# A change to a kernel

A Trainium2 kernel in raw Bass. Each change is traced through the code before it is run; then its result is given, and at the end why.

## The inputs

From the reference program:

~~~python
kernel_name = 'mk_gps_d2_gnn_r8_309ef2'
~~~

The reference program's inputs, by name, type and shape:

~~~text
x: float32 [1250, 1024]
src: int32 [20000]
dst: int32 [20000]
edge_type_2: int32 [20000]
L0_gnn_W: float32 [1024, 1024]
L0_gnn_b: float32 [1024]
L0_mix_W_qkv: float32 [1024, 3072]
L0_mix_gamma: float32 [1024]
L0_mix_beta: float32 [1024]
L0_mix_W_out: float32 [1024, 1024]
L0_mix_b_out: float32 [1024]
L0_ffn_w_gate: int32 [384, 1024]
L0_ffn_w_up: int32 [384, 1024]
L0_ffn_w_down: int32 [1024, 384]
L1_gnn_ln_weight: float32 [1024]
L1_gnn_W_rel: float32 [2, 1024, 286]
L1_gnn_W_root: float32 [1024, 286]
L1_gnn_conv_bias: float32 [286]
L1_gnn_wo_weight: float32 [286, 1024]
L1_mix_w_qkv: float32 [3072, 1024]
L1_mix_w_out: float32 [1024, 1024]
L1_mix_b_out: float32 [1024]
L1_ffn_Wg: float32 [1024, 8]
L1_ffn_W1: float32 [8, 1024, 256]
L1_ffn_b1: float32 [8, 256]
L1_ffn_W2: float32 [8, 256, 1024]
L1_ffn_b2: float32 [8, 1024]
~~~

## The kernel

This version passes the check below. Parts that the changes do not touch are left out, as marked.

~~~python
from contextlib import ExitStack
import numpy as np
import concourse.bass as bass
from concourse import mybir
F32 = mybir.dt.float32
F16 = mybir.dt.float16
I16 = mybir.dt.int16
I32 = mybir.dt.int32
U32 = mybir.dt.uint32
ALU = mybir.AluOpType
ACT = mybir.ActivationFunctionType
AX = mybir.AxisListType
NODES, DIM, EDGES = 1250, 1024, 20000
TN, NT = 128, 10
NP = TN * NT
LAST = NODES - TN * (NT - 1)
KD = DIM // 128
HEADS, DH = 16, 64
PAIRS = HEADS // 2
CH = ((0, 512), (512, 512), (1024, NODES - 1024))
HID = 384
FF, FFP = 286, 288
YOFF = (0, 128, FFP - 128)
NREL = 2
NE, HE = 8, 256
SS, BS = 2.0**8, 2.0**4
MT, MC = (2 * NODES + NE + NE * 127) // 128, 28
BLOCK = (3, 4, 5, 6, 0, 1, 2, 7)
PIECE, PIECES = 512, NE * 4096 // 512
# ... lines 30 to 36 left out
XS, WS, QS, VS, OS0 = 2.0**10, 2.0**8, 2.0**3, 2.0**6, 2.0**6
PS = QS * QS * DH**0.5
OS1, GS, AS, HS, YS = 2.0**4, 2.0**6, 2.0**6, 2.0**4, 2.0**4
SLOTS = [("mix0_qkv", 3 * PAIRS // 2), ("gnn0", 4), ("mix0_out", 4), ("ffn_up", 3), ("ffn_down", 1),
         ("gnn1", 3), ("gnn1_out", 1), ("mix1_qkv", PAIRS), ("mix1_out", 4)]
ATT = 6 + 6 * NT
TILES = [("mix0", PAIRS * ATT + PAIRS // 2 * NT), ("gnn0", 4 * NT), ("mix0_out", 4 * NT), ("agg0", 2 * NT), ("ffn_up", 18),
# ... lines 44 to 46 left out
TURNS = [("ln0", NT), ("lnO", NT), ("agg0", 2 * NT), ("ln1", NT), ("ln2", NT), ("gnn1", NT), ("tO", NT), ("ln3", NT)]
def firsts(table):
    at, out = 0, {}
# ... lines 50 to 53 left out
SLOT0, TILE0, TURN0 = firsts(SLOTS), firsts(TILES), firsts(TURNS)
# ... lines 55 to 58 left out
        self.eng, self.sem, self.base, self.local, self.reg, self.per = eng, sem, 0, 0, None, 0
# ... lines 60 to 62 left out
    def link(self, ins):
        ins.then_inc(self.sem, 1)
        self.local += 1
        self.eng.wait_ge(self.sem, self.value())
# ... lines 67 to 74 left out
def build_program(nc, A, out):
    with ExitStack() as ctx:
# ... lines 77 to 92 left out
        def sem(name):
            return ctx.enter_context(nc.semaphore(name))
        SCR, S1 = 40960, 10240
# ... lines 96 to 101 left out
        R0, R2, R1 = part(0, SCR + 10240), part(SCR + 10240, 40960), part(SCR + 51200, 40960)
        WR = region("WR", 12288 + 4 * 6144)
        SR = region("SR", S1 + 29000)
# ... lines 105 to 109 left out
        wst, wsti = WR(0, F32, 3072), WR(0, I32, 3072)
        wh = [WR(12288 + 12288 * s, F16, 3072) for s in range(2)]
        wl = [WR(12288 + 12288 * s + 6144, F16, 3072) for s in range(2)]
# ... lines 113 to 155 left out
        Hl = [SR(S1 + 5760, F16, NT, FFP, parts=TN), R0(SCR, F16, NT, FFP, parts=TN)]
# ... lines 157 to 161 left out
        yTh, yTl = R2(12032, F16, 3, NP), R2(19712, F16, 3, NP)
        cbias = R2(30720, F32, FF, parts=TN)
        qf = [SR(S1 + 5120 * s, F32, NP) for s in range(2)]
# ... lines 165 to 173 stand in the diff
        gs = [SR(S1 + 20480 + 320 * j, F32, NT, NE, parts=TN) for j in range(8)]
        g1 = [SR(S1 + 23040 + 40 * j, F32, NT, parts=TN) for j in range(4)]
        wg_f = SR(S1 + 23200, F32, KD, NE)
        wg_h, wg_l = SR(S1 + 23456, F16, KD, NE), SR(S1 + 23584, F16, KD, NE)
        b2s, b1s = SR(S1 + 23712, F16, DIM), SR(S1 + 25760, F16, HE)
        hT = [SR(S1 + 26272 + 1024 * s, F16, 2, 2, 128) for s in range(2)]
        ident_h = SR(S1 + 28320, F16, 128)
        cf = SR(S1 + 28576, F32, 86)
        node_id, node_ok, node_far = cf[:, 0:10], cf[:, 10:20], cf[:, 20:40]
        row_q, row_e, block_step, iota_tf, gid = cf[:, 40:41], cf[:, 41:42], cf[:, 42:50], cf[:, 50:78], cf[:, 78:86]
        c16 = SR(4096, F16, 432)
        iota_q, before, ones_h, iota_t, ids_h = (c16[:, 0:128], c16[:, 128:256], c16[:, 256:384], c16[:, 384:412],
                                                 c16[:, 412:432])
# ... lines 187 to 196 left out
        til, upto, first_t, first_s = (SR(1840 + 32 * j, F32, NE) for j in range(4))
# ... lines 198 to 200 left out
        tile_e, tile_b = SR(2272, F32, MC, NE), SR(3168, F32, MC, NE)
        blk_f, exp_f, spare_q, id_f = (SR(5120 + 112 * j, F32, MC) for j in range(4))
        blk_i, idx = SR(5568, I32, MC), SR(5680, U32, MC)
# ... lines 204 to 210 stand in the diff
        hr = [WR(34816 + 1024 * j, F16, 2, HE) for j in range(2)]
        WB = RB(2048, F16, NE, 8192)
        ident = sb("ident", [128, 128], F32)
# ... lines 214 to 220 left out
        units = sb("units", [128, 4], F32)
# ... lines 222 to 232 left out
        ps = ctx.enter_context(nc.psum_tensor("ps", [128, 4, 512], F32))
        pt = ctx.enter_context(nc.psum_tensor("pt", [128, 2, 2, 512], F32))
        pth = [pt[:, s, :, :].rearrange("p b c -> p (b c)").bitcast(F16).rearrange("p (b k n) -> p b k n", b=2, k=KD)
# ... lines 236 to 241 left out
        rows_d = nc.dram_tensor("rows_split", (NP, 2 * DIM), F16, kind="Internal").ap()
        moe_d = nc.dram_tensor("moe_split", (NE, 128, 8192), F16, kind="Internal").ap()
# ... lines 244 to 249 left out
        mm_done = sem("mm_done")
        evac = sem("evac")
# ... lines 252 to 260 left out
        turn_done = sem("turn_done")
# ... lines 262 to 300 left out
        pw_loaded = [sem("pw_loaded0"), sem("pw_loaded1")]
        pw_split, pw_saved = sem("pw_split"), [sem("pw_saved0"), sem("pw_saved1")]
        xr_hi, xr_ready, xr_saved = sem("xr_hi"), sem("xr_ready"), [sem("xr_saved0"), sem("xr_saved1")]
        sel_ready, pos_done, free_ready, fill_done = (sem("sel_ready"), sem("pos_done"), sem("free_ready"),
                                                      sem("fill_done"))
# ... lines 306 to 312 stand in the diff
        y_made, y_out = sem("y_made"), [sem("y_out0"), sem("y_out1")]
        summed = [sem("summed0"), sem("summed1")]
        stored = sem("stored")
        block = ctx.enter_context(nc.Block())
        def load(eng, n, dst, src):
            if not isinstance(n, int) or n > 0:
                eng.wait_ge(w_split, n)
            eng.dma_start(dst, src).then_inc(w_loaded, 16)
        def rows_of(i):
            return TN if i < NT - 1 else LAST
        def one(ap):
            return ap.rearrange("a p n -> p (a n)")
# ... lines 325 to 352 left out
        def norm_scale(pool, ch, stage, i):
            pool.wait_ge(mv_ready, NORM0[stage] + i + 1)
            at = slice(i, i + 1)
# ... lines 356 to 358 left out
            nc.gpsimd.tensor_tensor(nbias[:, at], negm[:, at], rstd[:, at], ALU.mult).then_inc(st_ready, 1)
        def turn_lows(dve, stage, i, s, hi, lo, scale):
            dve.wait_ge(turn_hi, i + (H0[stage] + 1))
            nc.vector.scalar_tensor_tensor(nodes_of(lo, i), turn_view(s), scale, nodes_of(hi, i),
                                           ALU.mult, ALU.subtract).then_inc(turn_lo, 1)
        def norm_dve(dve, ch, stage, hi, lo, scale, src=X):
# ... lines 365 to 373 left out
        def copy_one(act, stage, i, hi, scale):
            act.wait_ge(turn_done, TURN0[stage] + i + 1)
# ... lines 376 to 383 left out
        def turn8(s, src=None):
# ... lines 385 to 387 left out
            t.then_inc(turn_done, 1)
        def wait_ring(pe, T):
            if not isinstance(T, int) or T >= 4:
                pe.wait_ge(evac, T - 3)
        def three(o, terms):
            n, first = len(terms), None
            for k, (ah, al, bh, bl) in enumerate(terms):
                m = nc.tensor.matmul(o, ah, bh, start=(k == 0), stop=False)
                first = first or m
                nc.tensor.matmul(o, ah, bl, start=False, stop=False)
                m = nc.tensor.matmul(o, al, bh, start=False, stop=(k == n - 1))
            return first, m
        def gemm_nodes(pe, n, T, b, s, xh, xl, nk, width, chunks, kparts=None, tiles=range(NT)):
# ... lines 401 to 403 left out
            for i in tiles:
                for c in range(chunks):
                    t = i * chunks + c
                    wait_ring(pe, T + t)
                    cols, at = slice(c * width, (c + 1) * width), slice(i * TN, (i + 1) * TN)
# ... lines 409 to 413 left out
                    m.then_inc(mm_done, 1)
        def unit(pe, n, t, o, xh, xl, i):
            pe.wait_ge(w_split, n + 1)
            Wh, Wl = (w[n % 2][:, 0:2048].rearrange("p (k n) -> p k n", k=KD) for w in (wh, wl))
            at = slice(i * TN, (i + 1) * TN)
# ... lines 419 to 421 left out
            m.then_inc(mm_done, 1)
# ... lines 423 to 428 left out
        def gemm_features(pe, T, b, Wh, Wl, xh, xl, begin=False):
            for c, (off, w) in enumerate(CH):
# ... lines 431 to 435 left out
                m.then_inc(mm_done, 1)
# ... lines 437 to 441 left out
        def add_to_x(dve, T, b, i, cols, scale):
            dve.wait_ge(mm_done, T + 1)
# ... lines 444 to 454 left out
        def v0_pe_one(pe, d, T, i):
# ... lines 456 to 459 left out
            at = slice(i * TN, (i + 1) * TN)
# ... lines 461 to 508 left out
        def qk0_dve_one(dve, T, t):
# ... lines 510 to 512 left out
            nc.vector.scalar_tensor_tensor(scr[2 * j + 1][:, off:off + w], ps[:, (T + t) % 4, 0:w],
                                           QS / (XS * WS), scr[2 * j][:, off:off + w],
                                           ALU.mult, ALU.subtract).then_inc(evac, 1)
# ... lines 516 to 532 left out
        def attn_pe(pe, p, T, s):
            units = [(g, kb) for g in range(6) for kb in range(NT)]
            V, v0 = values_of(p)
            def score(u):
# ... lines 537 to 543 left out
                nc.tensor.matmul(o, keys, Qst[s][h][1][:, off:off + w],
                                 start=False, stop=True).then_inc(mm_done, 1)
# ... lines 546 to 567 left out
        def fold_pe(pe, p, h):
# ... lines 569 to 571 left out
            for i in range(NT):
                o, at = pt[0:TN, 1, i // 5, i % 5 * DH:(i % 5 + 1) * DH], slice(i * TN, (i + 1) * TN)
# ... lines 574 to 576 left out
        def attn_act(act, p, T, s):
            for u in range(60):
# ... lines 579 to 581 left out
                act.wait_ge(mm_done, T + (u + 1))
# ... lines 583 to 601 left out
        def acc_dve(dve, p, g):
# ... lines 603 to 605 left out
            nc.vector.scalar_tensor_tensor(otl[h][:, off:off + w], pt[:, 0, g % 2, 0:w], 1.0 / (PS * VS),
                                           oth[h][:, off:off + w], ALU.mult, ALU.subtract).then_inc(acc_out, 1)
# ... lines 608 to 612 left out
        def attn_dve(dve, p, T, s):
            for u in range(6 * NT):
                w, r = CH[GROUPS[u // NT][1]][1], rows_of(u % NT)
                dve.wait_ge(hi_done, T + (u + 1))
                nc.vector.scalar_tensor_tensor(Pl[u % 4][0:r, 0:w], ps[0:r, (T + u) % 4, 0:w], 0.0, Ph[u % 4][0:r, 0:w],
                                               ALU.max, ALU.subtract).then_inc(evac, 1)
# ... lines 619 to 632 left out
        def pairs1(eng, first, second, chain=None, per=0):
# ... lines 634 to 642 left out
            if chain:
                chain.leave(PAIRS // 2 - 1)
            p = PAIRS - 2
# ... lines 646 to 651 stand in the diff
                    w = CH[t][1]
                    view = lambda a, w=w: a[:, 0:w]
                else:
# ... lines 655 to 658 left out
        def _(pe):
# ... lines 660 to 703 left out
            def turn(i):
                s = i % 2
                pe.wait_ge(z_ready, Z0["agg0"] + i + 1)
                for a in range(2):
# ... lines 708 to 712 left out
                    t.then_inc(turn_done, 1)
            def gather(i, c):
                s, T = i % 2, T0 + 2 * i + c
                if c == 0:
                    pe.wait_ge(at_lo, i + 1)
                wait_ring(pe, T)
                _, m = three(ps[0:TN, T % 4, :],
                             [(ATh[s][:, k], ATl[s][:, k], G0[:, 0, k, c * 512:(c + 1) * 512],
                               G0[:, 1, k, c * 512:(c + 1) * 512]) for k in range(NT)])
                m.then_inc(mm_done, 1)
# ... lines 723 to 727 left out
            def ffn_up(u, h):
# ... lines 729 to 739 left out
                m.then_inc(mm_done, 1)
# ... lines 741 to 783 left out
            with pe.Fori(0, NT // 2) as q:
                for r in range(NREL):
                    pe.wait_ge(c_lo, q * 2 + (r + 1))
                    for l in range(2):
                        t = 3 * NT + 2 * r + l
                        wait_ring(pe, q * 4 + (T0 + t))
                        at = slice(l * TN, (l + 1) * TN)
                        _, m = three(ps[0:TN, (T0 + t) % 4, 0:FFP],
                                     [(Bh[r][:, k, at], Bl[r][:, k, at], Hh[r][:, k], Hl[r][:, k])
                                      for k in range(NT)])
                        m.then_inc(mm_done, 1)
            pe.wait_ge(y_done, 1)
            r0 = TURN0["gnn1"]
            for i in range(NT):
# ... lines 798 to 801 left out
                t.then_inc(turn_done, 1)
# ... lines 803 to 806 left out
            def qkv1(p, T, b, s):
                pe.wait_ge(w_split, p + (SLOT0["mix1_qkv"] + 1))
# ... lines 809 to 811 left out
                for i in range(NT):
                    wait_ring(pe, T + (3 + i))
                    at = slice(i * TN, (i + 1) * TN)
                    _, m = three(ps[0:TN, (b + 3 + i) % 4, 0:256],
                                 [(XTh[:, k, at], XTl[:, k, at], W[0][:, k, 128:384], W[1][:, k, 128:384])
                                  for k in range(KD)])
                    m.then_inc(mm_done, 1)
            def attend1(p, T, b, s):
# ... lines 820 to 825 left out
                for a in range(5):
# ... lines 827 to 831 left out
                    m.then_inc(mm_done, 1)
# ... lines 833 to 850 left out
                pe.wait_ge(turn_lo, r0 + i + 1)
                out1(0, i)
            for c in (1, 2):
                for i in range(NT):
                    out1(c, i)
            def gate(i):
                pe.wait_ge(turn_lo, r3 + i + 1)
                _, m = three(ps[0:TN, 0, 256 + i * NE:256 + (i + 1) * NE],
                             [(XM[i % 3][0][:, k], XM[i % 3][1][:, k], wg_h[:, k], wg_l[:, k]) for k in range(KD)])
                m.then_inc(gate_done, 1)
            for i in range(NT):
# ... lines 862 to 875 stand in the diff
            nc.tensor.matmul(ps[:, 1, 0:W], before, sel.rearrange("p i e -> p (i e)"), start=True, stop=False)
            for j in range(NT):
                m = nc.tensor.matmul(ps[:, 1, (j + 1) * NE:W].rearrange("p (i e) -> p i e", e=NE), ones_h,
                                     sel[:, j:j + 1].to_broadcast([128, NT - j, NE]), start=False, stop=(j == NT - 1))
# ... lines 880 to 884 left out
            for j in range(2 * NT):
                nc.tensor.matmul(ps[:, 2, 0:3 * MC], hotA[:, j], valB[:, j].rearrange("p a t -> p (a t)"),
                                 start=(j == 0), stop=False)
            pe.wait_ge(hotf_ready, 1)
            for j in range(2 * NE):
                m = nc.tensor.matmul(ps[:, 2, 0:MC], hotF[:, j], valF[:, j // NE, j % NE],
# ... lines 891 to 903 stand in the diff
            def up(t, e):
                pe.wait_ge(blk_loaded[min(t, NE - 1)], 16)
# ... lines 906 to 910 left out
                def w(at):
                    return WB[:, bass.ds(e, 1), at:at + HE].rearrange("p a n -> p (a n)")
# ... lines 913 to 930 left out
            def down(t, e, c):
# ... lines 932 to 935 left out
                def w(at):
                    return WB[:, bass.ds(e, 1), at:at + 512].rearrange("p a n -> p (a n)")
                o, h = ps[:, 2 + c, :], hT[t % 2]
                nc.tensor.matmul(o, pick_e[:, 1, t:t + 1].to_broadcast([128, 128]), b2s[:, c * 512:(c + 1) * 512],
                                 start=True, stop=False)
                for k in range(2):
                    hi, lo = 4096 + k * DIM + c * 512, 6144 + k * DIM + c * 512
                    nc.tensor.matmul(o, h[:, 0, k], w(hi), start=False, stop=False)
                    nc.tensor.matmul(o, h[:, 0, k], w(lo), start=False, stop=False)
                    m = nc.tensor.matmul(o, h[:, 1, k], w(hi), start=False, stop=(k == 1))
# ... lines 946 to 952 stand in the diff
            hidden_turn(0)
            for t in range(MT):
# ... lines 955 to 968 stand in the diff
            for i in range(2):
                norm_one(act, "ln0", i)
            for i in range(NT + 3):
                if i < NT:
                    copy_one(act, "ln0", i, XTh, XS)
# ... lines 974 to 989 left out
            for i in range(NT):
                for u in range(4 * i, 4 * i + 4):
                    g_high(u)
                act.wait_ge(turn_done, r0 + i + 1)
# ... lines 994 to 1004 left out
            with act.Fori(0, NT // 2) as j:
                for s in range(2):
                    i = j * 2 + s
                    act.wait_ge(t_ready, i + 1)
                    act.wait_ge(mm_done, i * 2 + (T0 - 2))
# ... lines 1010 to 1016 left out
            for u in range(9):
                T = TILE0["ffn_up"] + 2 * u
                w = CH[UP[u][1]][1]
                act.wait_ge(mm_done, T + 1)
                if u >= 2:
                    act.wait_ge(h_done, u - 1)
                nc.scalar.activation(sg[u % 2][:, 0:w], ps[:, T % 4, 0:w], ACT.Silu,
                                     scale=1.0 / (127.0 * XS)).then_inc(sg_ready, 1)
# ... lines 1025 to 1040 left out
            for r in range(NREL):
                for i in range(NT):
                    T = T0 + r * NT + i
                    act.wait_ge(mm_done, T + 1)
# ... lines 1045 to 1049 left out
            with act.Fori(0, NT // 2) as q:
                for r in range(NREL):
                    act.wait_ge(c_loaded[r], q * 16 + 16)
                    act.wait_ge(mm_done, q * 4 + (TILE0["gnn1"] + 3 * NT + 2 * r - 2))
# ... lines 1054 to 1057 left out
            for i in range(NT):
                act.wait_ge(turn_done, r0 + i + 1)
                nc.scalar.activation(yTh[:, :, i * TN:(i + 1) * TN], turn_view(i % 2, 3), ACT.Copy,
                                     scale=YS).then_inc(turn_hi, 1)
            def soft(T, b, E, s, view):
                e = s
                act.wait_ge(mm_done, T + 1)
                if not isinstance(E, int) or E >= 2:
                    act.wait_ge(k_done, E - 1)
                nc.scalar.activation(view(er[e]), view(ps[:, b % 4, :]), ACT.Relu,
                                     scale=1.0 / (XS * WS)).then_inc(e_relu, 1)
# ... lines 1069 to 1071 left out
            act.wait_ge(evac, TILE0["mix1_out"])
# ... lines 1073 to 1075 left out
            def copy3(i):
                act.wait_ge(turn_done, TURN0["ln3"] + i + 1)
                if i >= 3:
                    act.wait_ge(gate_done, i - 2)
                nc.scalar.activation(XM[i % 3][0].rearrange("p (b k) n -> p b k n", b=2), turn_view(i % 2), ACT.Copy,
                                     scale=XS).then_inc(turn_hi, 1)
            for i in range(NT):
# ... lines 1083 to 1089 left out
                nc.scalar.activation(xr[i % 2][:, 0], z[i % 2][:, 0:DIM], ACT.Copy, scale=XS).then_inc(xr_hi, 1)
# ... lines 1091 to 1093 left out
            nc.scalar.activation(gs[2], gs[1], ACT.Exp).then_inc(g_exp, 1)
            def rows_hi(t):
                act.wait_ge(xt_done, t + 1)
                if t >= 2:
                    act.wait_ge(u_done, t - 1)
                nc.scalar.activation(xT[t % 2][:, 0], pth[t % 2][:, 0], ACT.Copy).then_inc(xt_hi, 1)
            def up_hi(t):
# ... lines 1101 to 1103 left out
                nc.scalar.activation(hr[t % 2][:, 0], ps[:, 0, 0:HE], ACT.Relu, scale=1.0 / (XS * WS)).then_inc(u_hi, 1)
# ... lines 1105 to 1130 left out
        def _(pool):
# ... lines 1132 to 1157 left out
            def split_begin(n, width, scale):
                if not isinstance(n, int) or n >= 2:
                    pool.wait_ge(slot_begun, n)
                if scale == 1.0:
                    pool.wait_ge(w_float, n - SLOT0["ffn_up"] + 1)
# ... lines 1163 to 1173 left out
            def split_low(s, width):
                g.tensor_tensor(wl[s][:, 0:width], wst[:, 0:width], wh[s][:, 0:width], ALU.subtract).then_inc(w_split, 1)
            def split(n, s, width, scale=WS):
                split_begin(n, width, scale)
                if width == KD * FF:
                    split_gain(width)
                if scale != 1.0:
                    split_scale(width)
                split_high(s, width)
                split_low(s, width)
            def split_loop(n0, count, width):
                with pool.Fori(0, count // 2) as j:
                    ch.enter(j, 4)
                    for s in range(2):
                        split(j * 2 + (n0 + s), (n0 + s) % 2, width)
                ch.leave(count // 2)
# ... lines 1190 to 1196 left out
            for i in range(NT):
                norm_scale(pool, ch, "ln0", i)
                if i == 1:
                    split_begin(0, 2048, WS)
                    split_scale(2048)
                if i == 2:
# ... lines 1203 to 1208 stand in the diff
                if n == 2:
                    pool.wait_ge(e_pos, 1)
                    pool.wait_ge(e_clear, 16)
# ... lines 1212 to 1218 stand in the diff
            def gain(i):
                v = z[i % 2][:, 0:DIM]
                pool.wait_ge(z_normed, i + 1)
# ... lines 1222 to 1235 left out
            pool.wait_ge(mm_done, TILE0["mix0_out"])
# ... lines 1237 to 1243 left out
            for i in range(NT):
                pool.wait_ge(at_hi, i + 1)
                g.tensor_tensor(ATl[i % 2], t32, ATh[i % 2], ALU.subtract).then_inc(at_lo, 1)
# ... lines 1247 to 1265 left out
            def residual(i):
                pool.wait_ge(z_ready, Z0["ln2"] + i + 1)
                g.tensor_tensor(X[:, i], X[:, i], z[i % 2][:, 0:DIM], ALU.add).then_inc(zx_added, 1)
# ... lines 1269 to 1283 left out
                    residual(i - 1)
            pool.wait_ge(ms_ready, 1)
            g.tensor_tensor(ssq[:, :], ssq[:, :], halves[:, :], ALU.pow).then_inc(ms_root, 1)
# ... lines 1287 to 1304 stand in the diff
                split(n, n % 2, 2048)
            for i in range(NT):
# ... lines 1307 to 1316 stand in the diff
                    pool.wait_ge(summed[c], 16 * t)
                g.indirect_dma_start(out2, bass.IndirectOffsetOnAxis(idx2[:, c, t:t + 1], 0),
                                     yo[t % 3][:, c * 512:(c + 1) * 512], None,
                                     compute_op=ALU.add).then_inc(summed[c], 16)
# ... lines 1321 to 1333 stand in the diff
        def _(sp):
            for j, n in enumerate(("src", "dst", "edge_type_2")):
                sp.dma_start(ei[:, j], A[n].rearrange("(p t) -> p t", p=EP)).then_inc(e_loaded, 16)
            def x_rows(i):
                return A["x"][i * TN:i * TN + rows_of(i)]
            for i in range(NT):
# ... lines 1340 to 1342 left out
                if i == 1:
                    load(sp, 0, wst[:, 0:2048], A["w_mix0"][0])
# ... lines 1345 to 1350 stand in the diff
                    if n < SLOT0["gnn0"]:
                        load(sp, n, wst[:, 0:2048], A["w_mix0"][n])
# ... lines 1353 to 1358 stand in the diff
            load(sp, 13, wst[:, 0:2048], A["w_gnn0"][1])
            sp.wait_ge(e_moved, 16 * ET)
            sp.dma_start(bias_g, A["L0_gnn_b"].unsqueeze(0).to_broadcast([TN, DIM])).then_inc(gb_loaded, 16)
            sp.wait_ge(b_loaded, 32)
            sp.dma_start(bias_o, A["L0_mix_b_out"].unsqueeze(0).to_broadcast([TN, DIM])).then_inc(b_loaded, 16)
            sp.wait_ge(fold_out, HEADS)
            sp.dma_start(es, edges_d.rearrange("(t p q) c -> p t q c", p=128, q=4)).then_inc(e_back, 16)
            for i in range(NT):
# ... lines 1367 to 1374 left out
                sp.wait_ge(turn_done, TURN0["lnO"] + i + 1)
# ... lines 1376 to 1379 left out
            sp.wait_ge(mm_done, TILE0["agg0"])
# ... lines 1381 to 1390 left out
            sp.wait_ge(mm_done, TILE0["gnn1"])
            sp.dma_start(cbias, A["L1_gnn_conv_bias"].unsqueeze(0).to_broadcast([TN, FF])).then_inc(l_loaded, 16)
            for n in (25, 26):
                load(sp, n, wst[:, 0:KD * FF], A["w_gnn1"][n - SLOT0["gnn1"]])
            sp.wait_ge(w_split, SLOT0["gnn1_out"])
            sp.dma_start(wst, A["w_gnn1_out"]).then_inc(w_loaded, 16)
# ... lines 1397 to 1399 left out
            with sp.Fori(1, 5) as q:
                for r in range(NREL):
# ... lines 1402 to 1430 stand in the diff
                load(sp, n, wst[:, 0:2048], A["w_out1"][n - SLOT0["mix1_out"]])
            sp.wait_ge(turn_done, TURN0["tO"] + NT)
            sp.wait_ge(b2_clear, 1)
            for r in (0, 32):
                sp.dma_start(b2r[r:r + NE], A["L1_ffn_b2"]).then_inc(b2_loaded, 16)
                sp.dma_start(b1r[r:r + NE], A["L1_ffn_b1"]).then_inc(b2_loaded, 16)
            sp.dma_start(wg_f, A["L1_ffn_Wg"].rearrange("(k p) e -> p k e", p=128)).then_inc(gate_w, 16)
            sp.dma_start(cf, A["route_f"]).then_inc(gate_w, 16)
            sp.dma_start(c16, A["route_h"]).then_inc(gate_w, 16)
            def block_load(e):
                sp.dma_start(WB[:, BLOCK[e]], moe_d[e]).then_inc(blk_loaded[e], 16)
            block_load(0)
            block_load(1)
            for i in range(NT):
                sp.wait_ge(evac, TILE0["mix1_out"] + 3 * NT + i + 1)
# ... lines 1446 to 1452 left out
            sp.wait_ge(mm_done, TILE0["mix1_out"] + 4 * NT)
# ... lines 1454 to 1457 left out
            for c in range(2):
                sp.wait_ge(summed[c], 16 * MT)
        @block.vector
        def _(dve):
# ... lines 1462 to 1499 left out
            v.tensor_tensor(small[:, 0, 1:NB], small[:, 1, 1:NB], small[:, 1, 0:NB - 1],
                            ALU.subtract).then_inc(e_total, 1)
# ... lines 1502 to 1526 left out
            def g_sum(u):
                T, cols = T0 + u, slice(u // NT * 256, u // NT * 256 + 256)
                dve.wait_ge(mm_done, T + 1)
# ... lines 1530 to 1533 left out
            def g_low(u):
                dve.wait_ge(evac, T0 + u + 1)
                dve.wait_ge(g_hi, u + 1)
                stt(gstage[u % 4][:, 1], gtmp[u % 2], GS, gstage[u % 4][:, 0], ALU.mult,
                    ALU.subtract).then_inc(g_ready, 1)
# ... lines 1539 to 1686 left out
            v.tensor_scalar(rn[:, 1], ssq[:, :], HS / (XS * WS), None, ALU.mult).then_inc(rn_ready, 1)
# ... lines 1688 to 1693 left out
            for i in range(NT):
                T = T0 + i
                dve.wait_ge(mm_done, T + 1)
                stt(y[:, i, 0:FF], ps[0:TN, T % 4, 0:FF], rn[:, 0, i:i + 1], cbias, ALU.mult,
                    ALU.add).then_inc(evac, 1)
            for r in range(NREL):
                for i in range(NT):
                    T = T0 + (r + 1) * NT + i
                    dve.wait_ge(h_hi, r * NT + i + 1)
                    stt(Hl[r][:, i, 0:FF], ps[0:TN, T % 4, 0:FF], rn[:, 1, i:i + 1], Hh[r][:, i, 0:FF],
                        ALU.mult, ALU.subtract).then_inc(evac, 1)
            dve.wait_ge(evac, T0 + 3 * NT)
            v.engine_nop().then_inc(h_done, 2 * NT)
            def low(u, r):
                dve.wait_ge(c_hi, u + 1)
                v.tensor_tensor(Bl[r], Bi[r], Bh[r], ALU.subtract).then_inc(c_lo, 1)
            def mean_add(q, r, c0):
                for l in range(2):
                    t = 3 * NT + 2 * r + l
                    T, b = q * 4 + (T0 + t), (T0 + t) % 4
                    dve.wait_ge(mm_done, T + 1)
# ... lines 1715 to 1736 left out
            for i in range(NT):
                dve.wait_ge(turn_hi, H0["gnn1"] + i + 1)
                at = slice(i * TN, (i + 1) * TN)
                stt(yTl[:, :, at], turn_view(i % 2, 3), YS, yTh[:, :, at], ALU.mult,
                    ALU.subtract).then_inc(turn_lo, 1)
# ... lines 1742 to 1745 left out
            dve.wait_ge(turn_hi, H0["gnn1"] + NT)
# ... lines 1747 to 1767 left out
            def second1(p, T, b, s):
# ... lines 1769 to 1775 left out
                for a in range(5):
                    dve.wait_ge(mm_done, T + (a + 1))
# ... lines 1778 to 1782 left out
                    v.tensor_tensor(O1[:, 2 * a:2 * a + 2, bass.ds(p * 128, 128)]
                                    .rearrange("p l (h d) -> p l h d", h=2),
                                    o[:, :, 0:128].rearrange("p l (h d) -> p l h d", h=2),
                                    dd.unsqueeze(3).to_broadcast([TN, 2, 2, DH]), ALU.mult).then_inc(evac, 1)
# ... lines 1787 to 1807 left out
            stt(b2s[32:32 + NE], b2r[32:32 + NE], BS, b2s[32:32 + NE], ALU.mult,
                ALU.subtract).then_inc(b2_split, 1)
            dve.wait_ge(gate_w, 48)
            ch.link(v.tensor_scalar(wg_h, wg_f, WS, None, ALU.mult))
            stt(wg_l, wg_f, WS, wg_h, ALU.mult, ALU.subtract).then_inc(gate_split, 1)
            def row_low(i):
                dve.wait_ge(xr_hi, i + 1)
                stt(xr[i % 2][:, 1], z[i % 2][:, 0:DIM], XS, xr[i % 2][:, 0], ALU.mult, ALU.subtract).then_inc(xr_ready, 1)
            def low3(i):
                dve.wait_ge(turn_hi, i + (H0["ln3"] + 1))
                hi, lo = (a.rearrange("p (b k) n -> p b k n", b=2) for a in XM[i % 3])
                stt(lo, turn_view(i % 2), XS, hi, ALU.mult, ALU.subtract).then_inc(turn_lo, 1)
            for k in range(NT):
                out1(3, k)
                dve.wait_ge(evac, TILE0["mix1_out"] + 3 * NT + k + 1)
                norm_stats(ch, k, X[:, k])
                if k >= 2:
                    row_low(k - 2)
                if k >= 4:
# ... lines 1827 to 1831 left out
                low3(k)
            def wide(a):
                return a.unsqueeze(2).to_broadcast([TN, NT, NE])
            revs = gid.unsqueeze(1).to_broadcast([TN, NT, NE])
            dve.wait_ge(gate_done, NT)
            ch.link(v.memset(sel, 0.0))
            ch.link(v.tensor_scalar(gs[0], ps[0:TN, 0, 256:256 + NT * NE].rearrange("p (i e) -> p i e", e=NE),
                                    1.0 / (XS * WS), None, ALU.mult))
            ch.link(v.tensor_reduce(g1[0], gs[0], AX.X, ALU.max))
            v.tensor_tensor(gs[1], gs[0], wide(g1[0]), ALU.subtract).then_inc(g_mask, 1)
            dve.wait_ge(g_exp, 1)
            ch.link(v.tensor_reduce(g1[1], gs[2], AX.X, ALU.add))
            ch.link(v.reciprocal(g1[1], g1[1]))
            ch.link(v.tensor_tensor(gs[3], gs[2], wide(g1[1]), ALU.mult))
            def pick(p, o, top):
                ch.link(v.tensor_reduce(top, p, AX.X, ALU.max))
                ch.link(v.tensor_tensor(gs[4], p, wide(top), ALU.is_equal))
                ch.link(v.tensor_tensor(gs[4], gs[4], revs, ALU.mult))
                ch.link(v.tensor_reduce(g1[0], gs[4], AX.X, ALU.max))
# ... lines 1851 to 1855 left out
            v.tensor_tensor(sel[:, 0:NT], gs[6], gs[7], ALU.add).then_inc(sel_ready, 1)
# ... lines 1857 to 1896 left out
            for j, a in enumerate((ids_h, sv_h, sv_l)):
                m = v.tensor_tensor(valB[:, :, j], eqB, along(a, MC), ALU.mult)
# ... lines 1899 to 1903 left out
            ch.link(v.tensor_scalar(last_t, upto, -1.0, None, ALU.add))
            ch.link(v.tensor_tensor(eqF, each(iota_t, NE), along(last_t, MC), ALU.is_equal))
# ... lines 1906 to 1919 stand in the diff
            v.tensor_scalar(idx2[:, 0], id_f, 2.0, None, ALU.mult)
            v.tensor_scalar(idx2[:, 1], id_f, 2.0, 1.0, ALU.mult, ALU.add)
            ch.link(v.tensor_copy(sc_s, ps[:, 2, MC:2 * MC]))
            ch.link(v.tensor_tensor(sc_s, ps[:, 2, 2 * MC:3 * MC], sc_s, ALU.add))
            v.tensor_scalar(sc, sc_s, 1.0 / (SS * WS), None, ALU.mult).then_inc(sc_ready, 1)
            def rows_lo(t):
                dve.wait_ge(xt_done, t + 1)
                if t >= 2:
                    dve.wait_ge(u_done, t - 1)
                v.tensor_copy(xT[t % 2][:, 1], pth[t % 2][:, 1]).then_inc(xt_lo, 1)
            def up_lo(t):
                dve.wait_ge(u_hi, t + 1)
                ch.link(v.tensor_scalar(hm[t % 2], ps[:, 0, 0:HE], 1.0 / (XS * WS), 0.0, ALU.mult, ALU.max))
                v.tensor_tensor(hr[t % 2][:, 1], hm[t % 2], hr[t % 2][:, 0], ALU.subtract).then_inc(u_lo, 1)
# ... lines 1934 to 1958 left out
def lay_out(inputs):
# ... lines 1960 to 1977 left out
    gate, up = (kp(np.asarray(inputs[n]).T).reshape(128, KD, 3, 128) for n in ("L0_ffn_w_gate", "L0_ffn_w_up"))
# ... lines 1979 to 2006 left out
def kernel(**inputs):
# ... lines 2008 to 2011 left out
    A = {n: nc.dram_tensor(f"in_{n}", v.shape, mybir.dt.from_np(v.dtype), kind="ExternalInput").ap()
# ... lines 2013 to 2017 left out
~~~

## The check

Each version is built for the chip and then run in the instruction-level simulator with its race detector on. The run must end, and the outputs must be finite and agree with the reference within bounds. A version can fail by a data race, a semaphore race, a deadlock, NaN or inf, wrong values, a read of memory that it has not written, or a refusal by the build. The simulator fills memory that was never written with NaN and refuses most reads of bytes that still belong to an earlier tile.

## Change 1, to the kernel above

~~~diff
--- before.py
+++ after.py
@@ -165,9 +165,8 @@
         kf = [SR(S1 + 10240 + 5120 * s, F32, NT, 128, parts=TN) for s in range(2)]
         vf = [SR(S1 + 20480, F32, NT, 129, parts=TN), R0(SCR, F32, NT, 129, parts=TN)]
         er = [SR(2048 * j, F32, 512) for j in range(4)]
-        pst = [SR(S1 + 25640, F32, PIECE), SR(8192, F32, PIECE)]
-        psh = [R0(SCR + 5160 + 2048 * s, F16, PIECE) for s in range(2)]
-        psl = [R0(SCR + 6184 + 2048 * s, F16, PIECE) for s in range(2)]
+        pst = [wst[:, 2048 + PIECE * s:2048 + PIECE * (s + 1)] for s in range(2)]
+        psh, psl = [w[:, 2048:2048 + PIECE] for w in wh], [w[:, 2048:2048 + PIECE] for w in wl]
         XM = [[SR(S1 + 4096 * j + 2048 * h, F16, KD, TN) for h in range(2)] for j in range(3)]
         xr = [SR(S1 + 12288 + 4096 * s, F16, 2, DIM) for s in range(2)]
         b2r, b1r = SR(S1 + 12288, F32, DIM), SR(S1 + 16384, F32, HE)
@@ -204,7 +203,8 @@
         idx2 = SR(5792, U32, 2, MC)
         pick_e = SR(6016, F16, 2, MC)
         sc_s, sc = SR(6128, F32, MC), SR(6240, F32, MC)
-        xg = [WR(4096 * j, F16, 2, DIM) for j in range(3)]
+        xg = [WR(4096 * j, F16, 2, DIM) for j in range(3)] + [SR(S1 + 4096 * j, F16, 2, DIM) for j in range(2)]
+        NG = len(xg)
         yo = [WR(12288 + 4096 * j, F32, DIM) for j in range(3)]
         xT = [WR(24576 + 4096 * j, F16, 2, KD, 128) for j in range(2)]
         hm = [WR(32768 + 1024 * j, F32, HE) for j in range(2)]
@@ -306,7 +306,7 @@
         hot_ready, hotf_ready, route_done = sem("hot_ready"), sem("hotf_ready"), sem("route_done")
         blk_ready, idx_ready, sc_ready = sem("blk_ready"), sem("idx_ready"), sem("sc_ready")
         blk_loaded = [sem(f"blk_loaded{e}") for e in range(NE)]
-        xg_loaded = [sem(f"xg_loaded{j}") for j in range(3)]
+        xg_loaded = [sem(f"xg_loaded{j}") for j in range(NG)]
         xt_done, xt_hi, xt_lo = sem("xt_done"), sem("xt_hi"), sem("xt_lo")
         u_done, u_hi, u_lo = sem("u_done"), sem("u_hi"), sem("u_lo")
         ht_done, ht_hi, ht_lo = sem("ht_done"), sem("ht_hi"), sem("ht_lo")
@@ -646,6 +646,8 @@
             first(p + 1, T0 + 13 + 18 * p, T0 + 13 + 18 * p, 1)
             second(p, T0 + 26 + 18 * p, T0 + 26 + 18 * p, 0)
             second(p + 1, T0 + 13 + 18 * (p + 1), T0 + 13 + 18 * (p + 1), 1)
+        def pieces_of(p):
+            return range((p - 1) * PIECES // (PAIRS - 1), p * PIECES // (PAIRS - 1))
         def soft_tiles(soft, p, T, b, s):
             for t in range(13):
                 if t < 3:
@@ -862,14 +864,15 @@
                 out1(3, i)
                 if i >= 3:
                     turn3(i - 3)
-                if i == 4:
+                if i == 5:
                     pe.wait_ge(gate_split, 1)
-                if i >= 4:
-                    gate(i - 4)
+                if i >= 5:
+                    gate(i - 5)
             for i in range(NT - 3, NT):
                 turn3(i)
-                gate(i - 1)
-            gate(NT - 1)
+                gate(i - 2)
+            for i in (NT - 2, NT - 1):
+                gate(i)
             pe.wait_ge(evac, TILE0["mix1_out"] + 4 * NT)
             pe.wait_ge(sel_ready, 1)
             W = (NT + 1) * NE
@@ -891,13 +894,13 @@
                                      start=False, stop=(j == 2 * NE - 1))
             m.then_inc(route_done, 1)
             def rows_turn(t):
-                pe.wait_ge(xg_loaded[t % 3], 16 * (t // 3) + 16)
+                pe.wait_ge(xg_loaded[t % NG], 16 * (t // NG) + 16)
                 if t >= 2:
                     pe.wait_ge(xt_hi, t - 1)
                     pe.wait_ge(xt_lo, t - 1)
                 for b in range(2):
                     for k in range(KD):
-                        m = nc.tensor.transpose(pth[t % 2][:, b, k], xg[t % 3][:, b, k * 128:(k + 1) * 128], ident_h)
+                        m = nc.tensor.transpose(pth[t % 2][:, b, k], xg[t % NG][:, b, k * 128:(k + 1) * 128], ident_h)
                 m.then_inc(xt_done, 1)
             def block_of(t):
                 return nc.tensor.value_load(blk_i[0:1, t:t + 1], min_val=0, max_val=NE - 1)
@@ -946,7 +949,7 @@
                 m.then_inc(y_made, 1)
             pe.wait_ge(blk_ready, 1)
             pe.wait_ge(b2_split, 1)
-            e = block_of(0)
+            e, e1 = block_of(0), block_of(1)
             rows_turn(0)
             up(0, e)
             rows_turn(1)
@@ -955,14 +958,13 @@
                 if t + 2 < MT:
                     rows_turn(t + 2)
                 if t + 1 < MT:
-                    e1 = block_of(t + 1)
                     up(t + 1, e1)
                 down(t, e, 0)
+                e2 = block_of(t + 2) if t + 2 < MT else None
                 if t + 1 < MT:
                     hidden_turn(t + 1)
                 down(t, e, 1)
-                if t + 1 < MT:
-                    e = e1
+                e, e1 = e1, e2
         @block.scalar
         def _(act):
             T0 = TILE0["mix0"]
@@ -1203,6 +1205,14 @@
                     split_high(0, 2048)
                 if i == 4:
                     split_low(0, 2048)
+            def piece(p):
+                s = p % 2
+                pool.wait_ge(pw_loaded[s], 16 * (p // 2) + 16)
+                ch.link(g.tensor_tensor(pst[s], pst[s], units[:, 2:3].to_broadcast([128, PIECE]), ALU.mult))
+                if p >= 2:
+                    pool.wait_ge(pw_saved[s], 32 * (p // 2))
+                ch.link(g.tensor_tensor(psh[s], pst[s], units[:, 3:4].to_broadcast([128, PIECE]), ALU.mult))
+                g.tensor_tensor(psl[s], pst[s], psh[s], ALU.subtract).then_inc(pw_split, 1)
             split(1, 1, 2048)
             for n in range(2, 12):
                 split(n, n % 2, 2048)
@@ -1212,7 +1222,13 @@
                 for t in range((n - 2) * ET // 10, (n - 1) * ET // 10):
                     g.indirect_dma_start(edges_d, bass.IndirectOffsetOnAxis(pos[:, t:t + 1], 0),
                                          rec[:, t, :], None).then_inc(e_moved, 16)
+                for p in range(1, PAIRS):
+                    if n == (3 * p + 4) // 2:
+                        for k in pieces_of(p):
+                            piece(k)
             split(12, 0, 2048)
+            for k in pieces_of(PAIRS - 1):
+                piece(k)
             pool.wait_ge(b_loaded, 32)
             def scale(i):
                 norm_scale(pool, ch, "lnO", i)
@@ -1287,18 +1303,7 @@
             split(25, 1, KD * FF)
             split(26, 0, KD * FF)
             split(27, 1, 3072)
-            def piece(p):
-                s = p % 2
-                pool.wait_ge(pw_loaded[s], 16 * (p // 2) + 16)
-                ch.link(g.tensor_tensor(pst[s], pst[s], units[:, 2:3].to_broadcast([128, PIECE]), ALU.mult))
-                if p >= 2:
-                    pool.wait_ge(pw_saved[s], 32 * (p // 2))
-                ch.link(g.tensor_tensor(psh[s], pst[s], units[:, 3:4].to_broadcast([128, PIECE]), ALU.mult))
-                g.tensor_tensor(psl[s], pst[s], psh[s], ALU.subtract).then_inc(pw_split, 1)
-            for j in range(PAIRS):
-                split(28 + j, j % 2, 3072)
-                for p in range(j * PIECES // PAIRS, (j + 1) * PIECES // PAIRS):
-                    piece(p)
+            split_loop(28, 8, 3072)
             split(36, 0, 2048)
             add_bias(4, bcast[1])
             for n in (37, 38, 39):
@@ -1307,10 +1312,10 @@
                 norm_scale(pool, ch, "ln3", i)
             out2 = out.rearrange("n (c d) -> (n c) d", c=2)
             def gather(t):
-                if t >= 3:
-                    pool.wait_ge(xt_done, t - 2)
-                g.indirect_dma_start(xg[t % 3].rearrange("p b n -> p (b n)"), None, rows_d,
-                                     bass.IndirectOffsetOnAxis(idx[:, t:t + 1], 0)).then_inc(xg_loaded[t % 3], 16)
+                if t >= NG:
+                    pool.wait_ge(xt_done, t - NG + 1)
+                g.indirect_dma_start(xg[t % NG].rearrange("p b n -> p (b n)"), None, rows_d,
+                                     bass.IndirectOffsetOnAxis(idx[:, t:t + 1], 0)).then_inc(xg_loaded[t % NG], 16)
             def add_rows(t, c):
                 pool.wait_ge(y_out[c], t + 1)
                 if t >= 1:
@@ -1321,13 +1326,13 @@
             pool.wait_ge(idx_ready, 1)
             for s in range(2):
                 pool.wait_ge(xr_saved[s], 16 * (NT // 2))
-            for t in range(3):
+            for t in range(NG - 1):
                 gather(t)
             pool.wait_ge(sc_ready, 1)
             pool.wait_ge(stored, 16 * NT)
             for t in range(MT):
-                if t + 3 < MT:
-                    gather(t + 3)
+                if t + NG - 1 < MT:
+                    gather(t + NG - 1)
                 for c in range(2):
                     add_rows(t, c)
         @block.sync
@@ -1345,6 +1350,14 @@
             sp.dma_start(lnw[:, :], A["ln_weight"]).then_inc(lnw_loaded, 16)
             for n in (1, 2):
                 load(sp, n, wst[:, 0:2048], A["w_mix0"][n])
+            def piece_load(p):
+                sp.dma_start(pst[p % 2], A["w_moe"][p // 4, :, p % 4 * PIECE:(p % 4 + 1) * PIECE]
+                             ).then_inc(pw_loaded[p % 2], 16)
+            def piece_save(p):
+                at = p % 8 // 4 * 4096 + p % 4 * PIECE
+                sp.wait_ge(pw_split, p + 1)
+                sp.dma_start(moe_d[p // 8, :, at:at + PIECE], psh[p % 2]).then_inc(pw_saved[p % 2], 16)
+                sp.dma_start(moe_d[p // 8, :, at + 2048:at + 2048 + PIECE], psl[p % 2]).then_inc(pw_saved[p % 2], 16)
             shuffle(sp, 0, 0)
             for p in range(1, PAIRS):
                 for n in range((3 * p + 3) // 2, (3 * p + 6) // 2):
@@ -1353,6 +1366,15 @@
                     else:
                         load(sp, n, wst[:, 0:2048], A["w_gnn0"][n - SLOT0["gnn0"]])
                 shuffle(sp, p, p % 2)
+                if p == 1:
+                    for k in range(2):
+                        piece_load(k)
+                for k in pieces_of(p):
+                    piece_save(k)
+                    if k + 2 < PIECES:
+                        piece_load(k + 2)
+            for s in range(2):
+                sp.wait_ge(pw_saved[s], 16 * PIECES)
             sp.wait_ge(shuffled, SHUF * PAIRS)
             for j, n in enumerate(("L0_mix_gamma", "L0_mix_beta")):
                 sp.dma_start(bcast[j], A[n].unsqueeze(0).to_broadcast([TN, DIM])).then_inc(b_loaded, 16)
@@ -1402,29 +1424,9 @@
                     sp.wait_ge(c_lo, q * 2 + (r - 1))
                     sp.dma_start(Bi[r], bv[r, bass.ds(q, 1)].rearrange("q p b c -> p (q b) c")
                                  ).then_inc(c_loaded[r], 16)
-            def piece_load(p):
-                sp.dma_start(pst[p % 2], A["w_moe"][p // 4, :, p % 4 * PIECE:(p % 4 + 1) * PIECE]
-                             ).then_inc(pw_loaded[p % 2], 16)
-            def piece_save(p):
-                at = p % 8 // 4 * 4096 + p % 4 * PIECE
-                sp.wait_ge(pw_split, p + 1)
-                sp.dma_start(moe_d[p // 8, :, at:at + PIECE], psh[p % 2]).then_inc(pw_saved[p % 2], 16)
-                sp.dma_start(moe_d[p // 8, :, at + 2048:at + 2048 + PIECE], psl[p % 2]).then_inc(pw_saved[p % 2], 16)
-            load(sp, SLOT0["mix1_qkv"], wst, A["w_mix1"][0])
-            sp.wait_ge(turn_done, TURN0["gnn1"] + NT)
-            for p in range(2):
-                piece_load(p)
-            for j in range(PAIRS):
-                if j + 1 < PAIRS:
-                    load(sp, SLOT0["mix1_qkv"] + j + 1, wst, A["w_mix1"][j + 1])
-                else:
-                    load(sp, SLOT0["mix1_out"], wst[:, 0:2048], A["w_out1"][0])
-                for p in range(j * PIECES // PAIRS, (j + 1) * PIECES // PAIRS):
-                    piece_save(p)
-                    if p + 2 < PIECES:
-                        piece_load(p + 2)
-            for s in range(2):
-                sp.wait_ge(pw_saved[s], 16 * PIECES)
+            with sp.Fori(0, PAIRS) as i:
+                load(sp, i + SLOT0["mix1_qkv"], wst, one(A["w_mix1"][bass.ds(i, 1)]))
+            load(sp, SLOT0["mix1_out"], wst[:, 0:2048], A["w_out1"][0])
             sp.wait_ge(evac, TILE0["mix1_out"])
             sp.dma_start(bcast[1], A["L1_mix_b_out"].unsqueeze(0).to_broadcast([TN, DIM])).then_inc(b_loaded, 16)
             for n in (37, 38, 39):
@@ -1906,14 +1908,14 @@
             for i in range(2):
                 m = v.tensor_scalar(valF[:, i], eqF, node_id[:, i:i + 1], None, ALU.mult)
             m.then_inc(hotf_ready, 1)
+            ch.link(v.tensor_scalar(spare_q, iota_tf, upto[:, NE - 1:NE], row_q, ALU.is_ge, ALU.mult))
+            dve.wait_ge(route_done, 1)
+            ch.link(v.tensor_tensor(id_f, ps[:, 2, 0:MC], spare_q, ALU.add))
+            v.tensor_copy(idx, id_f).then_inc(idx_ready, 1)
             ch.link(v.tensor_tensor(tile_e, along(iota_tf, NE), each(first_t, MC), ALU.is_ge))
             ch.link(v.tensor_tensor(tile_b, tile_e, each(block_step, MC), ALU.mult))
             ch.link(v.tensor_reduce(blk_f, tile_b, AX.X, ALU.add))
             ch.link(v.tensor_reduce(exp_f, tile_e, AX.X, ALU.add))
-            ch.link(v.tensor_scalar(spare_q, iota_tf, upto[:, NE - 1:NE], row_q, ALU.is_ge, ALU.mult))
-            dve.wait_ge(route_done, 1)
-            ch.link(v.tensor_tensor(id_f, ps[:, 2, 0:MC], spare_q, ALU.add))
-            v.tensor_copy(idx, id_f).then_inc(idx_ready, 1)
             v.tensor_copy(blk_i, blk_f)
             v.tensor_scalar(pick_e[:, 0], exp_f, row_e, XS, ALU.is_equal, ALU.mult)
             v.tensor_scalar(pick_e[:, 1], exp_f, row_e, WS / BS, ALU.is_equal, ALU.mult).then_inc(blk_ready, 1)
~~~

### Trace

1. Hunks in order.
- `pst`, `psh`, `psl` move from SR/R0 to columns 2048 and up of `wst`, `wh`, `wl`.
- `xg` gains two buffers at SR S1+0 and S1+4096; NG = 5, with five `xg_loaded` semaphores.
- `pieces_of(p)` is new.
- PE runs `gate` one trip later, as `gate(i - 5)`.
- `rows_turn` uses `t % NG`, and block registers are loaded two ahead.
- Pool does `piece` inside the mix0 splits. Slots 28..35 use `split_loop`, and gathers run NG-1 ahead.
- SP does piece loads and saves in the mix0 loop, and a `Fori` loads `w_mix1`.
- DVE computes `idx` before `tile_e` and `blk_f`.

2. Bytes of the pieces. `wst` is 3072 fp32. `pst[0]` is 2048:2560 and `pst[1]` is 2560:3072. `psh` and `psl` take fp16 columns 2048:2560 of each `wh[s]`, `wl[s]`. Slots 0..12 are split at width 2048, and PE reads `w[n % 2][:, 0:2048]`. The ranges are disjoint. Whether left-out early buffers also lie in these gaps of WR is not shown.

3. Piece counts. PIECES = 8*4096/512 = 64. `pieces_of(1)` = 0..8, `pieces_of(2)` = 9..17, `pieces_of(7)` = 54..63, so all 64 are covered once. Pool places them after split n = (3p+4)//2, giving 3, 5, 6, 8, 9, 11, and p = 7 after `split(12)`. SP has loaded slots up to (3p+6)//2 - 1 before shuffle p, giving 3, 5, 6, 8, 9, 11, 12. The two sides match.

4. Can SP and Pool block each other? At p = 1 SP issues load 3, shuffle 1, piece loads 0 and 1, then waits `pw_split >= 1`. Pool reaches piece 0 after split 3, which needs load 3 and `slot_begun >= 3`. Pair 1 uses slots 0 and 2; shuffle 1 has to follow its projections, so slot 2 is begun. At p = 2 SP's load 5 waits `w_split >= 5`. Pool reaches split 4 after piece 8, whose load was issued after save 6. Pool stops at piece 11 until SP passes shuffle 2; pair 2 needs slots 3 and 4, both split by then. At p = 7 slots 9 and 11 serve pair 7, split before the pieces after slot 12. No cycle appears, though the bodies of `shuffle` and the PE pair loop are left out.

5. Piece semaphores. Piece 0 gives `pw_split` 1, then save 0 adds 32 to `pw_saved[0]`, and load 2 follows. Piece 2 waits `pw_loaded[0] >= 32` and `pw_saved[0] >= 32`; save 2 needs `pw_split >= 3`, so no later DMA can fill the count. Piece 63 waits `pw_saved[1] >= 992`. The end is 32*32 = 1024 = `16 * PIECES`. SP waits for that before the later full-width loads, and Pool's later full-width splits wait on `w_loaded`, directly or, for slot 23, through `w_float`, so `psh` is not overwritten early. `units[:, 2:3]` and `[:, 3:4]` are now read much earlier; their writer is in left-out lines.

6. The loops for mix1. `split_loop(28, 8, 3072)` gives n = 28..35 and s = n % 2. `ch.enter(j, 4)` expects four links per trip: scale and high, twice. SP loads slot i + 28 for i = 0..7 with wait `w_split >= i + 28`, and load 36 waits 36. The removed wait on `turn_done` guarded the old SR pieces; `load` of slot 28 preceded it before. `sp.wait_ge(evac, TILE0["mix1_out"])` is later still.

7. Gathers. Tiles 0..3 are issued first, then tile 4 at t = 0. Tile 5 waits `xt_done >= 1`, the transposes of tile 0; tile 26 waits 22. Each slot has its own semaphore. `xg[3]` and `xg[4]` overlie `XM[0]` and `XM[1]`; their last reader is PE `gate`, and `gate_done >= NT` precedes everything that leads to `idx_ready`. Routing operands, if any lie there, are read by PE before `route_done`, which DVE awaits before `idx`.

8. DVE reorder and block registers. `idx` needs `upto`, `iota_tf`, `row_q` and bank 2, with the link and `route_done` kept. `blk_ready` still follows `blk_i`, and `sc` still follows `blk_ready` as before. MT = 3524 // 128 = 27; at t = 25 and 26 `e2` is None, at t = 25 `up` uses e1 of tile 26, and at t = 26 no `up` runs. Sound.

9. Gate shift: can it deadlock? `copy3(j)` waits `gate_done >= j - 2`. `turn3(7)` needs copy 5, which needs gate 2, issued at i = 7. Gate 8 needs copy 8, which needs gate 5, issued in the tail. It proceeds.

10. Gate shift: what about bank 0? `gate(i)` writes `ps[0:TN, 0, 256 + i * NE:...]`, in bank 0. `out1(3, i)` uses the `ps` ring, its tile number being `TILE0["mix1_out"] + 3 * NT + i`, and the ring is modulo 4. Trips 5..8 contain one tile in bank 0 whatever the base is. DVE's `out1(3, k)` reads that tile. The question is what keeps PE's gate off bank 0 meanwhile.

11. Before the change, `gate(i - 4)` waited `turn_lo` for tile i-4. DVE has `if k >= 4:` after `out1(3, k)`, whose body (left out) appears to be `low3(k - 4)`. So that wait covered DVE's read of ring tile i. Now `gate(i - 5)` waits for `low3(i - 5)`, made at k = i-1. PE at trip i has just issued tile i, then `turn3(i - 3)`, which needs the turn buffer of tile i-5 and rows i-3. Neither wait covers DVE's read of tile i.

12. Take the trip where tile i is in bank 0. DVE, released by `mm_done`, reads bank 0, partitions 0:125; PE may write bank 0 at columns 256 and up, same quadrants. The Trainium skill's PSUM page says a TensorE write and a VectorE read on one bank and quadrant collide even at disjoint columns. Only the length of `turn3` separates them, which is timing and no semaphore. The tail gates wait for `low3(5)` and later, after k = 9, so they are clear.

13. Weighing. The piece move, gather depth and reordered routing close. The open place is the bank 0 write of `gate(i - 5)` against DVE's `out1(3, i)` read, possible on trips 5..8; it rests on the left-out index of `low3` and on `out1` using the ring. If it is ordered by an unseen wait, the version passes. The forecast is a PSUM bank conflict, with a pass close behind.

Verdict before the run: it fails with a data race (chance of passing: 48 in 100).

### Result

The version failed with a data race.

~~~text
PsumBankConflict: PSUM bank conflict (core 0): DVE READ(ps) and the earlier PE WRITE(ps) both use PSUM bank 0, partitions 0-31, and nothing orders them: the earlier instruction is PE instruction #13847 and engine DVE is only synchronized with PE instructions through #13828.
Prior Instruction I-14366 :  PE Matmult out=[dt.float32@ps_set+264:[[2048, 128], [1, 8]]] in=[dt.float16@SR_set+16936:[[19620, 128], [1, 8]], dt.float16@SR_set+7552:[[19620, 128], [1, 128]]] start_tensor_calc=False stop_tensor_calc=False tile_size=(128, 128) tile_position=(0, 0) 
Current Instruction I-31618 : DVE TensorScalarPtr wait:S[mm_done]>=957 out=[dt.float32@RB_set+29952:[[33280, 128], [1, 256]]] in=[dt.float32@ps_set:[[2048, 128], [1, 256]], 0.000244140625, dt.float32@RB_set+29952:[[33280, 128], [1, 256]]] op0=AluOpType.mult reverse0=False op1=AluOpType.add reverse1=False apply_transpose=False is_tensor_scalar_addr=False is_scalar_tensor_tensor=True is_tensor_tensor_scan=False negate_second_output=False  update:S[evac]++1
~~~

## Trying a fix

Steps 10 to 12 found this fault. The PE write at `ps` +264 is 256 + 8, `gate(1)`, issued on trip 6 by `gate(i - 5)`. The DVE read waits `mm_done` >= 957, so it takes ring tile 956, and 956 % 4 is bank 0. Nothing makes the gate wait for that read.

~~~diff
--- before.py
+++ after.py
@@ -868,4 +868,6 @@
                     pe.wait_ge(gate_split, 1)
                 if i >= 5:
+                    T3 = TILE0["mix1_out"] + 3 * NT + i
+                    pe.wait_ge(evac, T3 - T3 % 4 + 1)
                     gate(i - 5)
             for i in range(NT - 3, NT):
~~~

The new wait asks `evac` to count the newest bank 0 tile already issued, 957 from that tile's trip on, so its DVE read ends before the gate writes. Later trips wait for the same count, and the tail has no newer bank 0 tile. No cycle is visible: the old `gate(i - 4)` likely waited for DVE at least as far. The left-out ring and `low3` lines, or a hidden later fault in the routing or the two added `xg` buffers, remain the risk. Chance of passing: 85 in 100.

The patched version passed the check.

The run confirms that ordering `gate(1)` after DVE's bank 0 read removes the reported conflict, and that the new waits close no cycle in the simulator; the patched version was not run on a chip. The patch cures the fault. It gives up the overlap of that gate with DVE's read on trip 6, while the other trips likely gain nothing new to wait for. The piece move and gather depth stay, though no run tested them alone.

## Why change 1 failed

By the Trainium skill's PSUM page, a TensorE write and a VectorE read of one bank and quadrant must be ordered, even at disjoint columns.

Before the change, trip 6 ran `gate(2)`, whose `turn_lo` wait likely came after DVE's read of that trip's tile.

A chip is harmed if the two overlap: the PSUM page reports `PSUM_COLLISION` and wrong read data (not run).

The trace in hindsight. Steps 10 to 12 decided it. Step 11 rested on a guess at the left-out `low3(k - 4)`, and step 10 on the left-out ring use of `out1`. The message supports the ring use, and is in keeping with the guess.

Step 12 is false in "partitions 0:125": `TN` is 128, so the range is 0:128. Step 13's "possible on trips 5..8" likely narrows to trip 6.

The recounted piece counts, semaphore values, gather waits and MT = 27 hold. The patched version keeps the piece move, deeper gathers and DVE reorder and passes, which settles those doubts for the simulator. Step 6's four links per trip rested on left-out lines. No second fault showed.

To carry over. When a PE instruction that writes a fixed PSUM bank beside a rotating ring is moved to another trip, recompute which VectorE and ScalarE accesses its wait still covers, and compare them with the ring tile that falls in the same bank and quadrants on that trip.
